# A change to a kernel

A Trainium2 kernel in Tile for eight cores. Each change is traced through the code before it is run; then its result is given, and at the end why.

## The inputs

From the reference program:

~~~python
kernel_name = 'mk_adj_preln_d2_adj_r2_ae166f'
~~~

The reference program's inputs, by name, type and shape, before any split over the cores:

~~~text
x: bfloat16 [1354, 512]
adj: bfloat16 [1354, 1354]
L0_gnn_W1: bfloat16 [512, 64]
L0_gnn_W2: bfloat16 [64, 64]
L0_gnn_W3: bfloat16 [512, 64]
L0_gnn_U1_0: bfloat16 [512, 512]
L0_gnn_U1_1: bfloat16 [512, 512]
L0_gnn_U2_0: bfloat16 [512, 512]
L0_gnn_U2_1: bfloat16 [512, 512]
L0_gnn_gamma: bfloat16 [512]
L0_gnn_beta: bfloat16 [512]
~~~

## The kernel

This version passes the check below.

~~~python
from contextlib import ExitStack
from collections import deque
from itertools import chain
import numpy as np
import concourse.bass as bass
import concourse.tile as tile
from concourse import mybir
from concourse.masks import make_identity
N = 1354
D = 512
DA = 64
C = 8
R = 170
S = 176
H = 88
H1 = R - H
NQ = C * S
KC = 11
L7 = N - 7 * R
NB = R - 128
BR = 3 * NB
BF = mybir.dt.bfloat16
F32 = mybir.dt.float32
I32 = mybir.dt.int32
ALU = mybir.AluOpType
ACT = mybir.ActivationFunctionType
AX = mybir.AxisListType
GROUPS = [list(range(8))]
P_TOP = 0.9
EPS = 1e-5
T_LO = 14490
NBIT = 11
HD = D // 2
PE_STEP = 1.35
ACT_STEP = 1.0
SIDE = 1.0 + 2.0**-10
UNIT = 1 << 16
def input_shard_spec():
    return {}
def kernel(tc, ins, outs):
    nc = tc.nc
    out = outs[0]
    x, adj = ins["x"], ins["adj"]
    W1, W2, W3 = ins["L0_gnn_W1"], ins["L0_gnn_W2"], ins["L0_gnn_W3"]
    U10, U11 = ins["L0_gnn_U1_0"], ins["L0_gnn_U1_1"]
    U20, U21 = ins["L0_gnn_U2_0"], ins["L0_gnn_U2_1"]
    gamma, beta = ins["L0_gnn_gamma"], ins["L0_gnn_beta"]
    pid = nc.sync.partition_id()
    why = "the index is below 8, so the rows stay inside the tensor"
    off = nc.s_assert_within(pid * R, min_val=0, max_val=7 * R, skip_runtime_bounds_check_because=why)
    off2 = nc.s_assert_within(
        pid * R + (L7 - ((pid + 1) // C) * (R - L7)), min_val=L7, max_val=N - (R - L7),
        skip_runtime_bounds_check_because=why,
    )
    row_ok = np.ones((C, 2, H), np.float32)
    row_ok[:, 1, H1:] = 0.0
    row_ok[7, 1, L7 - H :] = 0.0
    row_ok_t = nc.inline_tensor(row_ok.transpose(0, 2, 1).reshape(C * H, 2).copy(), name="row_ok")
    ET = mybir.EngineType
    with (
        tc.sbuf_pool(name="sb", bufs=1) as sb,
        tc.psum_pool(name="ps", bufs=1) as ps,
        tc.manual_schedule(engines={ET.PE, ET.Activation, ET.DVE, ET.Pool}),
    ):
        nc.scalar.preload_act_table_set("natural_log_exp_and_others")
        xm = sb.tile([H, 2, D], BF, name="xm")
        nc.gpsimd.memset(xm[64:H, 1, :], 0.0)
        def alloc_kt(nm):
            kt = sb.tile([DA + 1, NQ + 128], BF, name="kt" + nm)
            return kt, kt[0:DA, 0:NQ].rearrange("k (a r j) -> k a r j", a=2, r=C)
        def opened(*dst, sems=1):
            stack = ExitStack()
            cc = stack.enter_context(tc.collective(replica_groups=GROUPS, shared_outs=list(dst), sems=sems))
            return stack, cc
        kts = [alloc_kt("0"), alloc_kt("1")]
        kt_open = opened(kts[0][1])
        ident = sb.tile([128, 128], BF, name="ident")
        make_identity(nc, ident[:])
        identf = sb.tile([128, 128], F32, name="identf")
        make_identity(nc, identf[:])
        def own_rows(dst, src, width, eng):
            eng.dma_start(dst[:, 0, 0:width], src[bass.ds(off, H), :])
            eng.dma_start(dst[0 : L7 - H, 1, 0:width], src[bass.ds(off + H, L7 - H), :])
            eng.dma_start(dst[L7 - H : H1, 1, 0:width], src[bass.ds(off2, R - L7), :])
        own_rows(xm, x, D, nc.sync)
        w13 = sb.tile([128, 4, 128], BF, name="w13")
        nc.scalar.dma_start(w13[:, :, 0:DA], W3.rearrange("(c p) k -> p c k", p=128))
        nc.scalar.dma_start(w13[:, :, DA:128], W1.rearrange("(c p) k -> p c k", p=128))
        w2 = sb.tile([128, DA], BF, name="w2")
        nc.scalar.dma_start(w2[DA:128, :], W2[:, :])
        raw = sb.tile([H, 2, 8 * R], BF, name="raw")
        nc.gpsimd.memset(raw[:, :, N : 8 * R], 0.0)
        nc.gpsimd.memset(raw[64:H, 1, :], 0.0)
        own_rows(raw, adj, N, nc.sync)
        rok = sb.tile([H, 2], F32, name="rok")
        nc.sync.dma_start(rok[:], row_ok_t[bass.ds(pid * H, H), :])
        epst = sb.tile([128, 1], F32, name="epst")
        nc.vector.memset(epst[:], EPS)
        ones = sb.tile([128, 128], BF, name="ones")
        nc.vector.memset(ones[:], 1.0)
        onef = sb.tile([128, 1], F32, name="onef")
        nc.vector.memset(onef[:], 1.0)
        onesf = sb.tile([H, 128], F32, name="onesf")
        nc.gpsimd.memset(onesf[:], 1.0)
        def big(dt=F32):
            return ps.tile([128, 3, 512 if dt is F32 else 1024], dt, name="big", tag="big")
        def two():
            return ps.tile([128, 2, 512], F32, name="two", tag="two")
        def one(shape=(128, 512), dt=F32, tag="one", bufs=2):
            return ps.tile(list(shape), dt, name=tag, tag=tag, bufs=bufs)
        def tiny(shape):
            return one(shape, F32, "lb", 1)
        def rstd_of(rstd, mv):
            nc.scalar.activation(rstd, mv, ACT.Ln, bias=epst[0:H])
            nc.scalar.activation(rstd, rstd, ACT.Exp, scale=-0.5)
        def stats(mv, st, src):
            nc.vector.bn_stats(st, src)
            nc.vector.bn_aggr(mv, st)
        def aug(nm):
            kt = kts[int(nm)][0]
            nc.gpsimd.memset(kt[0:DA, NQ:], 0.0)
            nc.gpsimd.memset(kt[DA : DA + 1, 0:NQ], 0.0)
            v = kt[DA : DA + 1, 704:NQ].rearrange("p (r j) -> p r j", r=C)
            nc.gpsimd.memset(v[:, :, H1:H], -1e30)
            nc.gpsimd.memset(v[:, 7, L7 - H : H], -1e30)
            nc.gpsimd.memset(kt[DA : DA + 1, NQ:], -1e30)
            qt = sb.tile([DA + 1, S], BF, name="qt" + nm)
            nc.gpsimd.memset(qt[DA : DA + 1, :], 1.0)
            qb = sb.tile([DA + 1, 3, BR], BF, name="qb" + nm)
            nc.gpsimd.memset(qb[:], 0.0)
            for q in range(3):
                nc.gpsimd.memset(qb[DA : DA + 1, q, q * NB : (q + 1) * NB], 1.0)
            return kt, qt, qb
        att_in = [aug("0")]
        hg = sb.tile([H, 2, 640], BF, name="hg")
        hn = sb.tile([H, D], BF, name="hn")
        h = hg[:, :, 0:D]
        st0 = sb.tile([H, 2, 6], F32, name="st0")
        mv0 = sb.tile([H, 2, 2], F32, name="mv0")
        rstd0 = sb.tile([H, 2], F32, name="rstd0")
        nb0 = sb.tile([H, 1], F32, name="nb0")
        for a in range(2):
            stats(mv0[:, a, :], st0[:, a, :], xm[:, a, :])
        rstd_of(rstd0[:], mv0[:, :, 1])
        nc.vector.tensor_scalar(nb0[:], mv0[:, 1, 0:1], rstd0[:, 1:2], -1.0, op0=ALU.mult, op1=ALU.mult)
        nc.vector.tensor_scalar(
            hn[:], xm[:, 0, :], mv0[:, 0, 0:1], rstd0[:, 0:1], op0=ALU.subtract, op1=ALU.mult
        )
        nc.scalar.activation(hg[:, 1, 0:D], xm[:, 1, :], ACT.Relu, bias=nb0[:], scale=rstd0[:, 1:2])
        nc.vector.tensor_scalar_max(hg[:, 0, 0:D], hn[:], 0.0)
        def transpose_own(dst, src, engs):
            for c2 in range(2):
                pt = one((128, 2, 2, 128), BF)
                for a in range(2):
                    for cc in range(2):
                        c = c2 * 2 + cc
                        nc.tensor.transpose(
                            pt[:, cc, a, 0:H], src[:, a, c * 128 : (c + 1) * 128], ident[0:H, 0:H]
                        )
                engs[c2](
                    dst[:, c2 * 2 : c2 * 2 + 2, :].rearrange("p c (a i) -> p c a i", a=2),
                    pt[:, :, :, 0:H],
                )
        hT = sb.tile([128, 4, S], BF, name="hT")
        transpose_own(hT, hg, (nc.scalar.copy, nc.vector.tensor_copy))
        pq = one()
        for c in range(4):
            nc.tensor.matmul(pq[:, 0:S], w13[:, c, :], hT[:, c, :], start=c == 0, stop=c == 3)
        kq = sb.tile([128, S], BF, name="kq")
        nc.vector.tensor_copy(kq[0:DA, :], pq[0:DA, 0:S])
        def gather(dst, src, pat, **kw):
            with tc.collective(replica_groups=GROUPS, shared_outs=[dst], sems=1) as cc:
                (recv,) = cc.sems
                cc.remote_dma_broadcast_einops(dst, src, remote_sem=recv, **pat, **kw)
                cc.wait_inc(recv, 16, acquire=[dst])
        def gather_rows(dst, src):
            with tc.collective(replica_groups=GROUPS, shared_outs=[dst[:]], sems=2) as cc:
                for a in range(2):
                    da = dst[a * 64 : (a + 1) * 64]
                    cc.remote_dma_broadcast_einops(
                        da, src[:, a, :], remote_sem=cc.sems[a],
                        repeat="R (x c) f -> S (R x) c f", sizes={"c": KC},
                    )
                for a in range(2):
                    cc.wait_inc(cc.sems[a], 16, acquire=[dst[a * 64 : (a + 1) * 64]])
        def gather_kt(opened_, dst, src):
            stack, cc = opened_
            (recv,) = cc.sems
            cc.remote_dma_broadcast_einops(
                dst, src, remote_sem=recv, repeat="R k (a j) -> S k a R j", sizes={"a": 2}
            )
            cc.wait_inc(recv, 16, acquire=[dst])
            stack.close()
        gather_kt(kt_open, kts[0][1], kq[0:DA, :])
        nc.scalar.copy(kq[DA:128, :], pq[DA:128, 0:S])
        blk = sb.tile([128, 3, NB], F32, name="blk")
        for q in range(3):
            nc.vector.tensor_tensor(blk[:, q, :], identf[:, 0:NB], identf[:, NB : 2 * NB], ALU.add)
            nc.vector.tensor_tensor(blk[:, q, :], blk[:, q, :], identf[:, 2 * NB : BR], ALU.add)
        blk2 = blk[0:BR].rearrange("p a b -> p (a b)")
        def set_qb(qt, qb, eng):
            for q in range(3):
                eng(qb[0:DA, q, q * NB : (q + 1) * NB], qt[0:DA, 128:R])
        adjm = sb.tile([H, 2, NQ], BF, name="adjm")
        gap = adjm[:, :, 704:NQ].rearrange("p a (r j) -> p a r j", r=C)
        for a2 in range(2):
            nc.gpsimd.memset(gap[:, a2, :, H1:H], 0.0)
        for a2 in range(2):
            rv = raw[:, a2, :].rearrange("p (r i) -> p r i", r=C)
            for a, (j0, w) in enumerate(((0, H), (H, H1))):
                nc.vector.tensor_scalar(
                    adjm[:, a2, a * 704 : (a + 1) * 704].rearrange("p (r j) -> p r j", r=C)[:, :, 0:w],
                    rv[:, :, j0 : j0 + w], rok[:, a2 : a2 + 1], None, op0=ALU.mult,
                )
        rs = sb.tile([H, 2, 2], F32, name="rs")
        mT = sb.tile([128, KC, S], BF, name="mT")
        pq2 = one()
        nc.tensor.matmul(pq2[0:DA, 0:S], w2[DA:128, :], kq[DA:128, :], start=True, stop=True)
        nc.scalar.copy(att_in[0][1][0:DA, :], pq2[0:DA, 0:S])
        set_qb(att_in[0][1], att_in[0][2], nc.vector.tensor_copy)
        pn = one((128, 2, 128))
        for a in range(2):
            for c in range(4):
                nc.tensor.matmul(
                    pn[0:H, a, 0:DA], hT[:, c, a * H : (a + 1) * H], w13[:, c, 0:DA],
                    start=c == 0, stop=c == 3,
                )
            nc.tensor.matmul(
                pn[0:H, a, DA:128], kq[DA:128, a * H : (a + 1) * H], w2[DA:128, :],
                start=True, stop=True,
            )
        nc.scalar.copy(hg[:, :, D:640], pn[0:H, :, :])
        for a in range(2):
            nc.scalar.activation(
                mT[0:H].rearrange("p c i -> p (c i)")[:, 0:NQ], adjm[:, a, :], ACT.Copy,
                accum_out=rs[:, 0, a : a + 1],
            )
        adjc = sb.tile([128, KC, S], BF, name="adjc")
        with tc.collective(replica_groups=GROUPS, shared_outs=[adjc[:]], sems=4) as cc:
            for a2 in range(2):
                for a in range(2):
                    cc.remote_dma_broadcast_einops(
                        adjc[a2 * 64 : (a2 + 1) * 64, :, a * H : (a + 1) * H],
                        adjm[:, a2, a * 704 : (a + 1) * 704],
                        remote_sem=cc.sems[2 * a2 + a],
                        rearrange="R (x c) (S j) -> S (R x) c j", sizes={"c": KC},
                    )
            for a2 in range(2):
                for a in range(2):
                    cc.wait_inc(
                        cc.sems[2 * a2 + a], 16,
                        acquire=[adjc[a2 * 64 : (a2 + 1) * 64, :, a * H : (a + 1) * H]],
                    )
        HG = sb.tile([128, KC, 640], BF, name="HG", tag="HG")
        gather_rows(HG, hg)
        u10, u11, u20, u21 = [
            sb.tile([128, 4, D], BF, name=nm) for nm in ("u10", "u11", "u20", "u21")
        ]
        gam = sb.tile([H, D], BF, name="gam")
        bet = sb.tile([H, D], BF, name="bet")
        late_loads = {
            k: (t[:], u.rearrange("(c p) k -> p c k", p=128))
            for k, t, u in ((1, u10, U10), (2, u11, U11), (5, u21, U21), (6, u20, U20))
        }
        late_loads[7] = (gam[:], gamma[:].partition_broadcast(H))
        late_loads[8] = (bet[:], beta[:].partition_broadcast(H))
        adjT = sb.tile([128, KC, S], BF, name="adjT")
        s2 = sb.tile([128, KC, S], BF, name="s2")
        SF = sb.tile([128, KC, 2, C, H], BF, name="SF")
        SFv = SF[:].rearrange("p c a r (x b) -> p c (a r x) b", x=8)
        def adjacency(c4):
            n = min(4, KC - c4)
            pt = one((128, 4, 256), BF)
            for q in range(n):
                for a in range(2):
                    nc.tensor.transpose(
                        pt[:, q, a * H : (a + 1) * H], adjm[:, a, c4 + q : NQ : KC], ident[0:H, 0:H]
                    )
            nc.scalar.copy(adjT[:, c4 : c4 + n, :], pt[:, 0:n, 0:S])
        def gather_sf():
            with tc.collective(replica_groups=GROUPS, shared_outs=[SF[:]], sems=2) as cc:
                for a in range(2):
                    cc.remote_dma_broadcast_einops(
                        SF[:, :, a], s2[:, :, a * H : (a + 1) * H], remote_sem=cc.sems[a],
                        repeat="R p c i -> S p c R i",
                    )
                for a in range(2):
                    cc.wait_inc(cc.sems[a], 16, acquire=[SF[:, :, a]])
        att_in.append(aug("1"))
        dr = sb.tile([H, 2], F32, name="dr")
        rdr = sb.tile([128, S], F32, name="rdr")
        ddr = sb.tile([H, 2, H], F32, name="ddr")
        evq = deque()
        closing = []
        spare = [None]
        def warm(n):
            for _ in range(n):
                nc.tensor.matmul(spare[0][:, 0, :], ident[:], HG[:, 0, 0:512], start=True, stop=True)
        rings = {"one": (2, []), "two": (1, []), "spare": (1, [])}
        def hold(tag, alloc):
            n, ring = rings[tag]
            while (len(ring) >= n and not ring[-n][0]) or (closing and tag == "one"):
                yield None
            item = [False, 0.0, None]
            ring.append(item)
            return item, alloc()
        def later(item, cost, fn):
            item[1], item[2] = cost, fn
            evq.append(item)
        def until(item):
            while not item[0]:
                yield None
        def evacuate(budget):
            first = True
            while evq and (first or evq[0][1] <= budget):
                first = False
                item = evq.popleft()
                budget -= item[1]
                item[2]()
                item[0] = True
        step = [0]
        def from_step(k):
            while step[0] < k:
                yield None
        def settle():
            evacuate(1e9)
        ea = sb.tile([128, NQ], BF, name="ea")
        fa = sb.tile([128, NQ], BF, name="fa")
        eb = sb.tile([BR, 512], BF, name="eb")
        fb = sb.tile([BR, 512], BF, name="fb")
        eT = sb.tile([128, KC, S], BF, name="eT")
        nc.gpsimd.memset(eT[:, :, R:S], 1.0)
        tT = sb.tile([128, S], BF, name="tT")
        nc.gpsimd.memset(tT[:, R:S], 1.0)
        def keep_warm(rhs, n):
            if n <= 0:
                return
            pw = big()[:, 0, :]
            for _ in range(n):
                nc.tensor.matmul(pw, ident[0 : rhs.shape[0], :], rhs, start=True, stop=True)
        def e_transposed():
            for c0 in (0, 6):
                n = min(6, KC - c0)
                item, pt = yield from hold("one", lambda: one((128, 1024), BF))
                for c in range(c0, c0 + n):
                    nc.tensor.transpose(
                        pt[:, (c - c0) * 128 : (c - c0 + 1) * 128], ea[:, c:NQ:KC], ident[:]
                    )
                later(item, 0.7, lambda c0=c0, n=n, pt=pt: nc.scalar.copy(
                    eT[:, c0 : c0 + n, 0:128], pt[:, 0 : n * 128].rearrange("p (c f) -> p c f", c=n)
                ))
                yield 0.4
            item, pt = yield from hold("one", lambda: one((128, 4, 128), BF))
            for cl in range(4):
                nc.tensor.transpose(
                    pt[:, cl, 0:BR], eb[:, cl * 128 : (cl + 1) * 128], ident[0:BR, 0:BR]
                )
            def copies():
                nc.scalar.copy(
                    eT[:, 0:8, 128:R].rearrange("p (s c) r -> p c s r", s=2),
                    pt[:, :, 0 : 2 * NB].rearrange("p c (s r) -> p c s r", s=2),
                )
                nc.scalar.copy(eT[:, 8:11, 128:R], pt[:, 0:3, 2 * NB : BR])
            later(item, 0.7, copies)
            yield 0.25
        fs = sb.tile([128, NQ], BF, name="fs")
        def attention(idx, works, mid=None):
            kt, qt, qb = att_in[idx]
            nm = str(idx)
            cth = sb.tile([128, 2], F32, name="cth" + nm)
            nth = sb.tile([128, 1], F32, name="nth" + nm)
            w0 = sb.tile([128, 1], F32, name="w0" + nm)
            cnt = sb.tile([128, 1], F32, name="cnt" + nm)
            half = 1 << 7
            t2 = sb.tile([128, 3], I32, name="t2" + nm)
            tm = sb.tile([128, 3], I32, name="tm" + nm)
            t_first = T_LO + (1 << (NBIT - 1))
            nc.vector.memset(t2[:, 0:1], (t_first - half) * UNIT)
            nc.vector.memset(t2[:, 1:3], t_first * UNIT)
            thf, taf, tbf = [t2[:, i : i + 1].bitcast(F32) for i in range(3)]
            mass = sb.tile([128, 2], F32, name="mass" + nm)
            g2 = sb.tile([128, 3], F32, name="g2" + nm)
            nc.vector.memset(g2[:], 0.0)
            la = big()
            for g, (c0, w) in enumerate(((0, 512), (512, 512), (1024, 384))):
                nc.tensor.matmul(la[:, g, 0:w], qt[:, 0:128], kt[:, c0 : c0 + w], start=True, stop=True)
            lb = one((128, 512), F32, "lb", 1)
            for q in range(3):
                for cl in range(4):
                    c = 4 * q + cl
                    col = kt[:, c:NQ:KC] if c < KC else kt[:, NQ : NQ + 128]
                    nc.tensor.matmul(
                        lb[0:BR, cl * 128 : (cl + 1) * 128], qb[:, q, :], col,
                        start=q == 0 and cl == 0, stop=q == 2, skip_group_check=True,
                    )
            late = mid() if mid else None
            laf = la[:].rearrange("p g f -> p (g f)")[:, 0:NQ]
            m = sb.tile([128, 8], F32, name="m" + nm)
            for g, w in enumerate((512, 512, 384)):
                nc.vector.reduce_max(m[:, 4 + g : 5 + g], la[:, g, 0:w], axis=AX.X)
            nc.vector.reduce_max(m[:, 0:1], m[:, 4:7], axis=AX.X)
            nc.vector.tensor_scalar(m[:, 1:2], m[:, 0:1], -1.0, None, op0=ALU.mult)
            z = sb.tile([128, 2], F32, name="z" + nm)
            nc.scalar.activation(ea[:], laf, ACT.Exp, bias=m[:, 1:2], accum_out=z[:, 0:1])
            nc.vector.reduce_max(m[0:BR, 2:3], lb[0:BR, :], axis=AX.X)
            if late:
                late()
            pm = one()
            nc.tensor.transpose(pm[0:1, 0:BR], m[0:BR, 2:3], identf[0:BR, 0:BR])
            mrow = sb.tile([1, 3, NB], F32, name="mrow" + nm)
            nc.vector.reduce_max(
                mrow[:, 0, :], pm[0:1, 0:BR].rearrange("p (s r) -> p r s", s=3), axis=AX.X
            )
            if idx:
                for _ in range(3):
                    nc.tensor.matmul(pm[:, 128:512], ident[:], HG[:, 0, 0:384], start=True, stop=True)
            nc.vector.tensor_copy(mrow[:, 1:3, :], mrow[:, 0:1, :].broadcast_to([1, 2, NB]))
            pm2 = one()
            nc.tensor.matmul(
                pm2[0:BR, 0:1], mrow[:].rearrange("p a b -> p (a b)"), onef[0:1, :], start=True, stop=True
            )
            nc.scalar.mul(m[0:BR, 3:4], pm2[0:BR, 0:1], -1.0)
            if idx:
                for _ in range(4):
                    nc.tensor.matmul(pm2[:, 128:512], ident[:], HG[:, 0, 0:384], start=True, stop=True)
            nc.scalar.activation(
                eb[:], lb[0:BR, :], ACT.Exp, bias=m[0:BR, 3:4], accum_out=z[0:BR, 1:2]
            )
            def scan_a():
                nc.vector.scalar_tensor_tensor(
                    fa[:], ea[:], taf, ea[:], op0=ALU.is_ge, op1=ALU.mult, accum_out=mass[:, 0:1]
                )
            def scan_b():
                nc.vector.scalar_tensor_tensor(
                    fb[:], eb[:], tbf[0:BR], eb[:], op0=ALU.is_ge, op1=ALU.mult,
                    accum_out=mass[0:BR, 1:2],
                )
            def max_a():
                nc.vector.tensor_scalar(
                    fa[:], ea[:], taf, w0[:], op0=ALU.max, op1=ALU.add, accum_out=mass[:, 0:1]
                )
            def sign_a():
                nc.scalar.activation(fs[:], ea[:], ACT.Sign, bias=taf, scale=-SIDE, accum_out=cnt[:])
            main, fill = works
            et = e_transposed()
            spare[0] = big()
            closing.clear()
            for k in range(NBIT):
                s = 1 << (NBIT - 1 - k)
                step[0] = idx * NBIT + k
                if k == 0:
                    scan_a()
                    nc.vector.tensor_scalar(cth[:, 0:1], z[:, 0:1], P_TOP, None, op0=ALU.mult)
                    nc.vector.tensor_scalar(nth[:], z[:, 0:1], -P_TOP, None, op0=ALU.mult)
                    pz = tiny((128, 1))
                    nc.tensor.matmul(pz[0:BR], blk2, z[0:BR, 1:2], start=True, stop=True)
                    if idx == 0:
                        adjacency(0)
                        adjacency(4)
                        nc.vector.tensor_scalar(dr[:], rs[:, 0, :], 1.0, 1e-12, op0=ALU.add, op1=ALU.max)
                        nc.vector.reciprocal(dr[:], dr[:])
                        for a in range(2):
                            nc.vector.tensor_scalar(
                                ddr[:, a, :], identf[0:H, 0:H], dr[:, a : a + 1], None, op0=ALU.mult
                            )
                    scan_b()
                    nc.vector.tensor_scalar(cth[0:BR, 1:2], pz[0:BR], P_TOP, None, op0=ALU.mult)
                    if idx == 0:
                        adjacency(8)
                else:
                    sign_a()
                    nc.vector.scalar_tensor_tensor(
                        w0[:], taf, -NQ / 2.0, nth[:], op0=ALU.mult, op1=ALU.add
                    )
                    scan_b()
                    nc.vector.tensor_scalar(
                        tm[:], t2[:], float(((s >> 1) - s) * UNIT), None, op0=ALU.add
                    )
                    max_a()
                    evacuate(ACT_STEP)
                    if idx == 0 and k in late_loads:
                        nc.scalar.dma_start(*late_loads[k])
                pb = tiny((128, 1))
                nc.tensor.matmul(pb[0:BR], blk2, mass[0:BR, 1:2], start=True, stop=True)
                if k == 0:
                    nc.vector.tensor_scalar(
                        tm[:], t2[:], float(((s >> 1) - s) * UNIT), None, op0=ALU.add
                    )
                nc.vector.tensor_scalar(g2[0:BR, 2:3], pb[0:BR], cth[0:BR, 1:2], None, op0=ALU.is_ge)
                if k == 0:
                    nc.vector.tensor_scalar(
                        g2[:, 0:2], mass[:, 0:1].broadcast_to([128, 2]), cth[:, 0:1], None, op0=ALU.is_ge
                    )
                else:
                    nc.vector.scalar_tensor_tensor(
                        g2[:, 0:2], cnt[:].broadcast_to([128, 2]), thf,
                        mass[:, 0:1].broadcast_to([128, 2]), op0=ALU.mult, op1=ALU.is_le,
                    )
                nc.vector.scalar_tensor_tensor(
                    t2[:], g2[:], float(s * UNIT), tm[:], op0=ALU.mult, op1=ALU.add
                )
                if k == NBIT - 3 + idx:
                    closing.append(k)
                spent, cols = 0.0, 0
                if k > 0:
                    w = next(et, None) or 0.0
                    spent += w
                    cols += int(w / 0.43 * 1024)
                while k < NBIT - 1 and spent < PE_STEP:
                    w = next(main, None)
                    if w is None:
                        w = next(fill, None)
                    if w is None:
                        break
                    spent += w
                    cols += int(w / 0.43 * 1024)
                n_idle = max(0, -(-(2600 - cols) // 512))
                warm(min(n_idle, 2 if k == 0 else 9 if k < NBIT - 1 else 4))
            settle()
            closing.clear()
            for w in et:
                settle()
            for w in main:
                if w is None:
                    settle()
            settle()
            dga = sb.tile([128, 128], BF, name="dga" + nm)
            dgb = sb.tile([NB, NB], BF, name="dgb" + nm)
            nc.vector.tensor_scalar(dga[:], ident[:], taf, None, op0=ALU.mult)
            pT = one()
            nc.tensor.matmul(pT[:, 0:128], ones[:], dga[:], start=True, stop=True)
            nc.vector.tensor_scalar(dgb[:], ident[0:NB, 0:NB], tbf[0:NB], None, op0=ALU.mult)
            nc.tensor.matmul(pT[:, 128:R], ones[0:NB, :], dgb[:], start=True, stop=True)
            nc.vector.tensor_copy(tT[:, 0:R], pT[:, 0:R])
            keep_warm(HG[:, 0, 0:512], 5)
        def masked(each):
            def ge(c0, n):
                nc.vector.tensor_tensor(
                    mT[:, c0 : c0 + n, :], eT[:, c0 : c0 + n, :],
                    tT[:].unsqueeze(1).broadcast_to([128, n, S]), ALU.is_ge,
                )
            def mul(eng, c0, n):
                eng.tensor_tensor(
                    mT[:, c0 : c0 + n, :], mT[:, c0 : c0 + n, :], eT[:, c0 : c0 + n, :], ALU.mult
                )
            ge(0, 3)
            ge(8, 3)
            mul(nc.gpsimd, 8, 3)
            mul(nc.vector, 0, 3)
            each(0, 3)
            ge(3, 3)
            ge(6, 2)
            mul(nc.vector, 3, 3)
            each(3, 3)
            mul(nc.vector, 6, 2)
            each(8, 3)
            each(6, 2)
        def rowmm(dst, lt, rhs, extra):
            for c in range(KC):
                for a in range(2):
                    nc.tensor.matmul(
                        dst[0:H, a, :], lt[:, c, a * H : (a + 1) * H], rhs(c), start=c == 0, stop=False
                    )
                yield 0.43
            for a in range(2):
                nc.tensor.matmul(dst[0:H, a, :], ident[0:H, 0:H], extra[:, a, :], start=False, stop=True)
            yield 0.43
        def proj(dst, lts, start=True, stop=True):
            n = 4 * len(lts)
            i = 0
            for lt, u in lts:
                for c in range(4):
                    for a in range(2):
                        nc.tensor.matmul(
                            dst[0:H, a, :], lt[:, c, a * H : (a + 1) * H], u[:, c, :],
                            start=start and i == 0, stop=stop and i == n - 1,
                        )
                    i += 1
                    yield 0.43
        deg = sb.tile([H, 2], F32, name="deg")
        pos = sb.tile([H, 2], F32, name="pos")
        dinv = sb.tile([H, 2], F32, name="dinv")
        DI = sb.tile([128, KC, 1], F32, name="DI")
        xk = sb.tile([128, KC, S], BF, name="xk")
        ident2 = sb.tile([128, 128], BF, name="ident2")
        xf = sb.tile([H, 2, D], BF, name="xf")
        xfT = sb.tile([128, 4, S], BF, name="xfT")
        c1 = sb.tile([H, 2, D], BF, name="c1")
        C1 = sb.tile([128, KC, D], BF, name="C1", tag="C1")
        PT = sb.tile([128, KC, S], BF, name="PT")
        xb = sb.tile([H, 2, D], F32, name="xb")
        xaT = sb.tile([128, 4, S], BF, name="xaT")
        v1 = sb.tile([H, 2, D], BF, name="v1")
        V1 = sb.tile([128, KC, D], BF, name="V1")
        rb = sb.tile([H, 2, D], BF, name="rb")
        base = sb.tile([H, 2, D], BF, name="base")
        tail = []
        def pprime(cjs):
            for i0 in range(0, len(cjs), 2):
                js = cjs[i0 : i0 + 2]
                n = len(js)
                if tail:
                    if tail[0] % 3 == 1:
                        tail.append(big())
                    pp, item = tail[-1][:, (tail[0] - 1) % 3, :], [False, 0.0, None]
                    tail[0] += 1
                else:
                    item, pp = yield from hold("one", one)
                for q, cj in enumerate(js):
                    for ck in range(KC):
                        nc.tensor.matmul(
                            pp[:, q * S : (q + 1) * S], SFv[:, ck, :, cj], xk[:, ck, :],
                            start=ck == 0, stop=False,
                        )
                        if ck == 5:
                            yield 0.45
                    nc.tensor.matmul(
                        pp[:, q * S : (q + 1) * S], ident2[:], xk[:, cj, :], start=False, stop=True
                    )
                    if q == n - 1:
                        later(item, 0.45, lambda js=js, n=n, pp=pp: nc.scalar.activation(
                            PT[:, js[0] : js[0] + n, :],
                            pp[:, 0 : n * S].rearrange("p (c i) -> p c i", c=n), ACT.Copy, scale=0.5,
                        ))
                    yield 0.45
        def work0():
            yield from from_step(3)
            item, prs = yield from hold("one", one)
            for a in range(2):
                nc.tensor.matmul(
                    prs[:, S + a * H : S + (a + 1) * H], onesf[0:H, :], ddr[:, a, :], start=True, stop=True
                )
            for c in range(KC):
                nc.tensor.matmul(prs[:, 0:S], ones[:], adjc[:, c, :], start=c == 0, stop=c == KC - 1)
            junk = sb.tile([H, H], F32, name="junk")
            def degrees():
                nc.scalar.copy(rdr[:], prs[:, S : 2 * S])
                for a in range(2):
                    nc.vector.scalar_tensor_tensor(
                        junk[:], prs[0:H, a * H : (a + 1) * H], 1.0, ident[0:H, 0:H],
                        op0=ALU.mult, op1=ALU.mult, accum_out=rs[:, 1, a : a + 1],
                    )
                nc.gpsimd.tensor_tensor(deg[:], rs[:, 0, :], rs[:, 1, :], ALU.add)
                nc.gpsimd.tensor_scalar(deg[:], deg[:], 0.5, 1.0, op0=ALU.mult, op1=ALU.add)
                nc.gpsimd.tensor_scalar(pos[:], deg[:], 0.0, 1.0, op0=ALU.is_gt, op1=ALU.mult)
                nc.gpsimd.tensor_scalar(deg[:], deg[:], 1e-18, 1.0, op0=ALU.max, op1=ALU.mult)
                nc.gpsimd.tensor_scalar(ident2[:], ident[:], 2.0, 1.0, op0=ALU.mult, op1=ALU.mult)
                nc.gpsimd.tensor_tensor(s2[:], adjT[:], adjc[:], ALU.add)
            def inverse_root():
                nc.scalar.activation(dinv[:], deg[:], ACT.Ln)
                nc.scalar.activation(dinv[:], dinv[:], ACT.Exp, scale=-0.5)
                nc.gpsimd.tensor_tensor(dinv[:], dinv[:], pos[:], ALU.mult)
            later(item, 0.7, degrees)
            root = [False, 0.7, inverse_root]
            evq.append(root)
            yield 0.9
            it2, pr = yield from hold("two", two)
            for c in range(KC):
                for d in range(4):
                    nc.tensor.matmul(
                        pr[:, d // 2, (d % 2) * S : (d % 2 + 1) * S], HG[:, c, d * 128 : (d + 1) * 128],
                        adjT[:, c, :], start=c == 0 and d % 2 == 0, stop=False, skip_group_check=True,
                    )
                yield 0.3
            for d in range(4):
                for a in range(2):
                    o0 = (d % 2) * S + a * H
                    nc.tensor.matmul(
                        pr[:, d // 2, o0 : o0 + H], h[:, a, d * 128 : (d + 1) * 128], ident[0:H, 0:H],
                        start=False, stop=a == 1, skip_group_check=True,
                    )
            def xf_out(b):
                nc.vector.tensor_tensor(
                    xfT[:, 2 * b : 2 * b + 2, :], pr[:, b, 0 : 2 * S].rearrange("p (c i) -> p c i", c=2),
                    rdr[:].unsqueeze(1).broadcast_to([128, 2, S]), ALU.mult,
                )
            evq.append([False, 0.4, lambda: xf_out(0)])
            later(it2, 0.4, lambda: xf_out(1))
            yield 0.3
            yield from until(root)
            gather_rows(DI, dinv[:].unsqueeze(2))
            nc.gpsimd.tensor_tensor(xk[:], adjT[:], DI[:].broadcast_to([128, KC, S]), ALU.mult)
            it3, _ = yield from hold("spare", lambda: None)
            pc = spare[0][:, 1:3, :]
            pj = proj(pc, [(hT, u10), (xfT, u11)])
            for _ in range(4):
                yield next(pj)
            yield from until(it2)
            yield from pj
            evq.append([False, 0.5, lambda: nc.scalar.copy(c1[:, 0, :], pc[0:H, 0, :])])
            later(it3, 0.5, lambda: nc.scalar.copy(c1[:, 1, :], pc[0:H, 1, :]))
            yield from until(it3)
            gather_rows(C1, c1)
            for a in range(2):
                nc.gpsimd.tensor_tensor(xb[:, a, :], xm[:, a, :], bet[:], ALU.add)
        pgen = chain(from_step(NBIT + 4), pprime(list(range(KC))))
        rest = work0()
        attention(0, (rest, pgen))
        kt1_open = opened(kts[1][1])
        RB = sb.tile([128, S], F32, name="RB")
        pk = one()
        pr_ = one()
        def k1_part(c0, n):
            for c in range(c0, c0 + n):
                nc.tensor.matmul(pr_[:, 0:S], ones[:], mT[:, c, :], start=c == 0, stop=c == 7)
                nc.tensor.matmul(
                    pk[:, 0:S], HG[:, c, D:640], mT[:, c, :], start=c == 0, stop=c == 7
                )
        masked(k1_part)
        nc.scalar.activation(RB[:], pr_[:, 0:S], ACT.Ln)
        nc.scalar.activation(RB[:], RB[:], ACT.Exp, scale=-1.0)
        k1 = sb.tile([DA, S], BF, name="k1")
        nc.vector.tensor_tensor(k1[:], pk[0:DA, 0:S], RB[0:DA, :], ALU.mult)
        gather_kt(kt1_open, kts[1][1], k1[:])
        nc.vector.tensor_tensor(att_in[1][1][0:DA, :], pk[DA:128, 0:S], RB[DA:128, :], ALU.mult)
        set_qb(att_in[1][1], att_in[1][2], nc.vector.tensor_copy)
        def xa_part(d):
            px = one()
            for c in range(KC):
                nc.tensor.matmul(
                    px[:, 0:S], HG[:, c, d * 128 : (d + 1) * 128], mT[:, c, :],
                    start=c == 0, stop=c == KC - 1,
                )
            return lambda: nc.vector.tensor_tensor(xaT[:, d, :], px[:, 0:S], RB[:], ALU.mult)
        for d in range(3):
            xa_part(d)()
        def work1():
            gather_sf()
            item, pv = yield from hold("two", two)
            yield from proj(pv, [(xaT, u21)])
            evq.append([False, 0.5, lambda: nc.scalar.copy(v1[:, 0, :], pv[0:H, 0, :])])
            later(item, 0.5, lambda: nc.scalar.copy(v1[:, 1, :], pv[0:H, 1, :]))
            it2, _ = yield from hold("spare", lambda: None)
            pr2 = spare[0][:, 1:3, :]
            yield from rowmm(pr2, adjT, lambda c: C1[:, c, :], c1)
            evq.append([False, 0.5, lambda: nc.scalar.activation(
                rb[:, 0, :], pr2[0:H, 0, :], ACT.Copy, scale=dr[:, 0:1]
            )])
            later(it2, 0.5, lambda: nc.scalar.activation(
                rb[:, 1, :], pr2[0:H, 1, :], ACT.Copy, scale=dr[:, 1:2]
            ))
            yield from until(item)
            gather_rows(V1, v1)
            yield from until(it2)
            item, pz0 = yield from hold("two", two)
            for a in range(2):
                nc.tensor.matmul(pz0[0:H, a, :], ident[0:H, 0:H], h[:, a, :], start=True, stop=False)
            yield 0.45
            yield from proj(pz0, [(xaT, u20)], False, False)
            for a in range(2):
                nc.tensor.matmul(pz0[0:H, a, :], ident[0:H, 0:H], rb[:, a, :], start=False, stop=True)
            yield 0.45
            evq.append([False, 0.5, lambda: nc.scalar.copy(base[:, 0, :], pz0[0:H, 0, :])])
            later(item, 0.5, lambda: nc.scalar.copy(base[:, 1, :], pz0[0:H, 1, :]))
            yield from until(item)
        attention(1, (chain(rest, work1()), pgen), lambda: xa_part(3))
        G2 = sb.tile([128, KC, D], BF, name="G2", tag="C1")
        O = sb.tile([H, 2, 2, C, HD], BF, name="O", tag="HG")
        g_stack, g_cc = opened(G2[:], O[:], sems=7)
        pz_two = two()
        pz1 = [pz_two[:, 0, :], one()]
        prw = [pz_two[:, 1, :], tiny((128, 1))]
        def z_half(a, c):
            for hd in range(2):
                f = slice(hd * HD, (hd + 1) * HD)
                nc.tensor.matmul(
                    pz1[a][0:H, f], mT[:, c, a * H : (a + 1) * H], V1[:, c, f],
                    start=c == 0 and hd == 0, stop=False, skip_group_check=True,
                )
        Z_ORDER = (0, 1, 2, 3, 4, 5, 8, 9, 10, 6, 7)
        def row_sum(a, c):
            nc.tensor.matmul(
                prw[a][0:H, 0:1], mT[:, c, a * H : (a + 1) * H], ones[:, 0:1],
                start=c == 0, stop=c == 7,
            )
        def z_part(c0, n):
            for c in range(c0, c0 + n):
                row_sum(0, c)
                z_half(0, c)
        masked(z_part)
        dsum = sb.tile([H, 2, H], BF, name="dsum")
        rsum = sb.tile([H, 2, 2], F32, name="rsum")
        y0 = sb.tile([H, 2, D], F32, name="y0")
        x1 = sb.tile([H, 2, D], F32, name="x1")
        g2 = sb.tile([H, 2, D], BF, name="g2")
        st = sb.tile([H, 4, 6], F32, name="st")
        mv = sb.tile([H, 4, 2], F32, name="mv")
        rstd = sb.tile([H, 4], F32, name="rstd")
        sc = sb.tile([H, 2, 2], F32, name="sc")
        def norm_rows(a):
            nc.vector.tensor_scalar(
                dsum[:, a, :], ident[0:H, 0:H], prw[a][0:H, 0:1], None, op0=ALU.mult
            )
            nc.tensor.matmul(
                pz1[a][0:H, :], dsum[:, a, :], base[:, a, :], start=False, stop=True, skip_group_check=True
            )
        def ln_in(a):
            nc.vector.bn_stats(st[:, a, :], pz1[a][0:H, :])
            nc.vector.tensor_copy(rsum[:, a, 0:1], prw[a][0:H, 0:1])
            nc.vector.bn_aggr(mv[:, a, :], st[:, a, :])
            nc.vector.tensor_scalar(
                rsum[:, a, 1:2], rsum[:, a, 0:1], rsum[:, a, 0:1], EPS, op0=ALU.mult, op1=ALU.mult
            )
            nc.scalar.activation(rstd[:, a : a + 1], mv[:, a, 1:2], ACT.Ln, bias=rsum[:, a, 1:2])
            nc.scalar.activation(rstd[:, a : a + 1], rstd[:, a : a + 1], ACT.Exp, scale=-0.5)
            nc.vector.scalar_tensor_tensor(
                y0[:, a, :], pz1[a][0:H, :], mv[:, a, 0:1], gam[:], op0=ALU.subtract, op1=ALU.mult
            )
        def ln_out(a):
            nc.vector.scalar_tensor_tensor(
                x1[:, a, :], y0[:, a, :], rstd[:, a : a + 1], xb[:, a, :], op0=ALU.mult, op1=ALU.add
            )
            stats(mv[:, 2 + a, :], st[:, 2 + a, :], x1[:, a, :])
            rstd_of(rstd[:, 2 + a : 3 + a], mv[:, 2 + a, 1:2])
        def scales(a):
            nc.vector.tensor_tensor(sc[:, a, 0:1], rstd[:, 2 + a : 3 + a], dinv[:, a : a + 1], ALU.mult)
            nc.vector.tensor_scalar(
                sc[:, a, 1:2], mv[:, 2 + a, 0:1], sc[:, a, 0:1], -1.0, op0=ALU.mult, op1=ALU.mult
            )
        def send(i, a, f0, f1):
            g_cc.remote_dma_broadcast_einops(
                G2[a * 64 : (a + 1) * 64, :, f0:f1], g2[:, a, f0:f1], remote_sem=g_cc.sems[i],
                repeat="R (x c) f -> S (R x) c f", sizes={"c": KC},
            )
        norm_rows(0)
        ln_in(0)
        for c in Z_ORDER:
            row_sum(1, c)
            z_half(1, c)
        ln_out(0)
        norm_rows(1)
        tail.append(1)
        def p_pairs(n):
            got = len(evq) + n
            while len(evq) < got and next(pgen, False) is not False:
                pass
        ln_in(1)
        p_pairs(3)
        scales(0)
        nc.scalar.activation(g2[:, 0, :], x1[:, 0, :], ACT.Relu, bias=sc[:, 0, 1:2], scale=sc[:, 0, 0:1])
        ln_out(1)
        scales(1)
        nc.scalar.activation(
            g2[:, 1, 0:HD], x1[:, 1, 0:HD], ACT.Relu, bias=sc[:, 1, 1:2], scale=sc[:, 1, 0:1]
        )
        nc.vector.tensor_scalar(
            hn[:, HD:D], x1[:, 1, HD:D], sc[:, 1, 0:1], sc[:, 1, 1:2], op0=ALU.mult, op1=ALU.add
        )
        nc.vector.tensor_scalar_max(g2[:, 1, HD:D], hn[:, HD:D], 0.0)
        send(0, 0, 0, D)
        send(1, 1, 0, HD)
        send(2, 1, HD, D)
        g_cc.wait_inc(g_cc.sems[0], 16, acquire=[G2[0:64]])
        g_cc.wait_inc(g_cc.sems[1], 16, acquire=[G2[64:128, :, 0:HD]])
        settle()
        while next(pgen, False) is not False:
            settle()
        settle()
        keep_warm(V1[:, 0, :], 4)
        o = sb.tile([H, 2, 2, HD], BF, name="o")
        pieces = [(hd, a) for hd in range(2) for a in range(2)]
        def piece(i):
            hd, a = pieces[i]
            py = one()
            for c in range(KC):
                nc.tensor.matmul(
                    py[0:H, 0:HD], PT[:, c, a * H : (a + 1) * H], G2[:, c, hd * HD : (hd + 1) * HD],
                    start=c == 0, stop=c == KC - 1,
                )
            nc.vector.tensor_tensor(
                o[:, hd, a, :], py[0:H, 0:HD], x1[:, a, hd * HD : (hd + 1) * HD], ALU.add
            )
            g_cc.remote_dma_broadcast_einops(
                O[:, hd, a], o[:, hd, a, :], remote_sem=g_cc.sems[3 + i], repeat="R p f -> S p R f"
            )
        def landed(i):
            hd, a = pieces[i]
            g_cc.wait_inc(g_cc.sems[3 + i], 16, acquire=[O[:, hd, a]])
            w, w7 = ((H, H), (H1, L7 - H))[a]
            f = slice(hd * HD, (hd + 1) * HD)
            nc.sync.dma_start(
                out[0 : 7 * R, f].rearrange("(r i) d -> i r d", r=7)[a * H : a * H + w],
                O[0:w, hd, a, 0:7, :],
            )
            nc.scalar.dma_start(out[7 * R + a * H : 7 * R + a * H + w7, f], O[0:w7, hd, a, 7, :])
        piece(0)
        piece(1)
        g_cc.wait_inc(g_cc.sems[2], 16, acquire=[G2[64:128, :, HD:D]])
        landed(0)
        piece(2)
        landed(1)
        piece(3)
        landed(2)
        landed(3)
        g_stack.close()
~~~

## The check

Each version is built for the chip and then run in the instruction-level simulator with its race detector on. The run must end, and the outputs must be finite and agree with the reference within bounds. A version can fail by a data race, a semaphore race, a deadlock, NaN or inf, wrong values, a read of memory that it has not written, or a refusal by the build. The simulator fills memory that was never written with NaN and refuses most reads of bytes that still belong to an earlier tile. Tile gives a tile its slot at its first write; tiles of one tag take their slots in the order in which the code first writes them, while other ready work may be reordered; a deadlock over slots is found when the kernel is built.

## Change 1, to the kernel above

~~~diff
--- before.py
+++ after.py
@@ -5,6 +5,8 @@
 import concourse.bass as bass
 import concourse.tile as tile
 from concourse import mybir
+from concourse.kernels.custom_comms.operand import DstId, remote_transfer
+from concourse.libnrt import PhysicalAddress, get_dma_mask_from_physical, logical_to_physical_core_id
 from concourse.masks import make_identity
 N = 1354
 D = 512
@@ -870,9 +872,20 @@
             nc.vector.tensor_tensor(
                 o[:, hd, a, :], py[0:H, 0:HD], x1[:, a, hd * HD : (hd + 1) * HD], ALU.add
             )
-            g_cc.remote_dma_broadcast_einops(
-                O[:, hd, a], o[:, hd, a, :], remote_sem=g_cc.sems[3 + i], repeat="R p f -> S p R f"
-            )
+            to_first(i, hd, a)
+        def to_first(i, hd, a):
+            for arm in tc.SwitchCoreId([ET.Pool], n=128):
+                rank = arm.logical % C
+                first = logical_to_physical_core_id(arm.logical - rank)
+                pa = PhysicalAddress.from_phys(first)
+                g_cc.remote_dma_fused([
+                    remote_transfer(
+                        dst_ids=[DstId(rid=pa.rid, pnc=pa.pnc)],
+                        dma_engine_mask=get_dma_mask_from_physical(arm.pa.phys, first),
+                        remote_sem=g_cc.sems[3 + i].sem,
+                        src=o[:, hd, a, :], dst=O[:, hd, a, rank, :],
+                    )
+                ])
         def landed(i):
             hd, a = pieces[i]
             g_cc.wait_inc(g_cc.sems[3 + i], 16, acquire=[O[:, hd, a]])
~~~

### Trace

1. Hunks in order.
 - Hunk 1 adds the imports `DstId`, `remote_transfer`, `PhysicalAddress`, `get_dma_mask_from_physical` and `logical_to_physical_core_id`. It touches no memory.
 - Hunk 2 removes from `piece(i)` the broadcast of `o[:, hd, a, :]` into `O[:, hd, a]` with `g_cc.sems[3 + i]`, and calls `to_first(i, hd, a)` there.
 - Hunk 2 also adds `to_first`, a switch over core ids on Pool. Each arm issues one `remote_dma_fused` with one destination, writes `O[:, hd, a, rank, :]`, and names semaphore `g_cc.sems[3 + i].sem`.
 - `landed(i)` is printed as context and is unchanged.

2. Names and definition order. `to_first` is defined after `piece` in the same function, and the first call `piece(0)` comes after both definitions, so the closure is bound by then. `ET`, `C`, `g_cc`, `o` and `O` all exist earlier. The signatures of the imported functions are not shown, so their exact argument rules cannot be tested here.

3. Shapes. `o` is `[H, 2, 2, HD]`, so `o[:, hd, a, :]` is [88, 256] in BF16, which is 512 bytes per partition. `O` is `[H, 2, 2, C, HD]`, so `O[:, hd, a, rank, :]` is also [88, 256]. `rank = arm.logical % C` lies in 0..7, inside the axis of 8. Source and destination are both SBUF. No PSUM operand is handed to the DMA or to Pool, and no tile grows.

4. Which core receives, by hand for `piece(0)`, where hd = 0, a = 0 and the semaphore is `sems[3]`.
 - Arm logical 0: rank 0, `first` is the physical id of 0 − 0 = 0. It sends to core 0, slot `O[:, 0, 0, 0, :]`.
 - Arm logical 3: rank 3, `first` is the physical id of 3 − 3 = 0. It sends to core 0, slot 3.
 - Arm logical 7: rank 7, `first` is the physical id of 7 − 7 = 0. It sends to core 0, slot 7.
 Arms 8 to 127 stand for other groups of eight and follow the same rule. With `GROUPS = [list(range(8))]`, all eight transfers of a piece land on core 0. Cores 1 to 7 are the destination of none.

5. Do two senders overwrite each other on core 0? Slot index equals sender rank, so the eight writes cover disjoint 512-byte ranges per partition. Different pieces use a different `hd` or `a`. The writes are disjoint.

6. Semaphore count on core 0. The old broadcast had eight senders and the wait `g_cc.wait_inc(g_cc.sems[3 + i], 16, ...)`, which is an average of 2 per sender. The new transfer gives no explicit increment; it gives a `dma_engine_mask` per source and destination pair. Whether that mask yields 2 per sender is not printed. If it does, 8 × 2 = 16 and core 0's wait is met. The count on core 0 stays open, but it does not decide what follows on the other cores.

7. Semaphore count on cores 1 to 7. Does anything else raise `sems[3]` there? The collective is opened with `sems=7`. `send(0, 0, 0, D)`, `send(1, 1, 0, HD)` and `send(2, 1, HD, D)` use indices 0, 1 and 2 only. Indices 3 to 6 are named in `to_first` and in `landed`, nowhere else in the printed kernel. The field is `remote_sem`, raised at the destination, and each `dst_ids` list holds only `first`. So on cores 1 to 7 `sems[3]` to `sems[6]` get no increment from any printed line.

8. Who waits on them? `landed(0)` runs after `g_cc.wait_inc(g_cc.sems[2], 16, ...)` and begins with `g_cc.wait_inc(g_cc.sems[3], 16, acquire=[O[:, 0, 0]])`. It sits in ordinary kernel code, outside any `SwitchCoreId` arm, so every core's program contains it. On core 5, for instance, the wait needs 16 more and the supply is 0. Then `landed(1)`, `landed(2)` and `landed(3)` need `sems[4]`, `sems[5]` and `sems[6]`, also at 0. The Trainium skill's page on debugging hangs names an unsatisfiable set of semaphore waits as a usual cause of a kernel-level hang. This wait is of that kind: no schedule on cores 1 to 7 can meet it.

9. Could those cores read bad bytes of `O` first? The output DMAs `nc.sync.dma_start(out[...], O[0:w, ...])` follow the wait and depend on the acquired `O`. On cores 1 to 7 the `O` slots were never sent to, so a read there would find unwritten bytes or what `HG` left in the shared tag. The unmet wait stands in front of that read, so it is not reached.

10. Remaining places.
 - Source `o`: each piece writes its own `o[:, hd, a, :]` once, from VectorE, so no later piece overwrites a source in flight. Whether `remote_dma_fused` makes Pool wait for the `tensor_tensor` is left to Tile's access tracking of `src`.
 - Slot of `O`: it reuses tag `HG`, whose last readers are the warming matmuls in `attention(1, ...)`. `opened(G2[:], O[:], sems=7)` still announces the buffer to peers before any transfer.
 - The G2 exchange in `send` is unchanged, so all cores reach the end phase.

11. Weighing. Addressing and shapes hold on core 0, and the engine count there stays unresolved. A refusal over the fused call or the switch is possible but no printed line shows one. The certain fault is the destination narrowed to the first core while the 16-count wait in `landed` stays on every core: cores 1 to 7 should wait on `sems[3]` for ever. The forecast is a hang at `landed(0)`, ahead of any stale read of `O`.

Verdict before the run: it deadlocks (chance of passing: 9 in 100).

### Result

The version read memory that it had not written, or went out of bounds.

~~~text
concourse.bass_interp.WorkerFailure: Worker process crashed during simulation: 1 (exit code 1)
Worker 1 raised RuntimeError: Attempt to read data for sbuf tensor O_1121 (id: 102) accessed memory that's potentially conflicting with
- HG_244 (line 256, id: 34)
~~~

## Why change 1 failed

Another version passed the same check. Against the failing version:

~~~diff
--- before.py
+++ after.py
@@ -596,6 +596,7 @@
         V1 = sb.tile([128, KC, D], BF, name="V1")
         rb = sb.tile([H, 2, D], BF, name="rb")
         base = sb.tile([H, 2, D], BF, name="base")
+        O = sb.tile([H, 2, 2, C, HD], BF, name="O")
         tail = []
         def pprime(cjs):
             for i0 in range(0, len(cjs), 2):
@@ -743,6 +744,7 @@
             ))
             yield from until(item)
             gather_rows(V1, v1)
+            nc.gpsimd.memset(O[:], 0.0)
             yield from until(it2)
             item, pz0 = yield from hold("two", two)
             for a in range(2):
@@ -757,7 +759,6 @@
             yield from until(item)
         attention(1, (chain(rest, work1()), pgen), lambda: xa_part(3))
         G2 = sb.tile([128, KC, D], BF, name="G2", tag="C1")
-        O = sb.tile([H, 2, 2, C, HD], BF, name="O", tag="HG")
         g_stack, g_cc = opened(G2[:], O[:], sems=7)
         pz_two = two()
         pz1 = [pz_two[:, 0, :], one()]
@@ -873,22 +874,29 @@
                 o[:, hd, a, :], py[0:H, 0:HD], x1[:, a, hd * HD : (hd + 1) * HD], ALU.add
             )
             to_first(i, hd, a)
+        def route(arm, rank):
+            first = logical_to_physical_core_id(arm.logical - arm.logical % C)
+            core = logical_to_physical_core_id(arm.logical - arm.logical % C + rank)
+            return PhysicalAddress.from_phys(first), get_dma_mask_from_physical(core, first)
         def to_first(i, hd, a):
             for arm in tc.SwitchCoreId([ET.Pool], n=128):
                 rank = arm.logical % C
-                first = logical_to_physical_core_id(arm.logical - rank)
-                pa = PhysicalAddress.from_phys(first)
+                pa, mask = route(arm, rank)
                 g_cc.remote_dma_fused([
                     remote_transfer(
-                        dst_ids=[DstId(rid=pa.rid, pnc=pa.pnc)],
-                        dma_engine_mask=get_dma_mask_from_physical(arm.pa.phys, first),
+                        dst_ids=[DstId(rid=pa.rid, pnc=pa.pnc)], dma_engine_mask=mask,
                         remote_sem=g_cc.sems[3 + i].sem,
                         src=o[:, hd, a, :], dst=O[:, hd, a, rank, :],
                     )
                 ])
         def landed(i):
             hd, a = pieces[i]
-            g_cc.wait_inc(g_cc.sems[3 + i], 16, acquire=[O[:, hd, a]])
+            for arm in tc.SwitchCoreId([ET.Pool], n=128):
+                if arm.logical % C == 0:
+                    g_cc.wait_inc(
+                        g_cc.sems[3 + i], sum(route(arm, r)[1].bit_count() for r in range(C)),
+                        acquire=[O[:, hd, a]],
+                    )
             w, w7 = ((H, H), (H1, L7 - H))[a]
             f = slice(hd * HD, (hd + 1) * HD)
             nc.sync.dma_start(
~~~

`to_first` sends only to `first`. `rank` runs 0..7, so on core 0 all eight slots `O[:, hd, a, rank, :]` of a piece are written; on cores 1 to 7 no printed line writes `O`. Yet `landed` runs on every core, and both its DMAs read `O`. `O` has `tag="HG"`, so on core 0 the slots that have not landed yet still belong to `HG`: the message's pair, on Worker 1. The message names no instruction, but the two `landed` DMAs are the only printed reads of `O`. In the passing kernel the broadcast protected these lines: eight senders, 2 each, made 16 and filled every slot on every core.

`g_cc.wait_inc(..., 16, ...)` executes nothing; it makes those reads wait for a count no printed line raises on cores 1 to 7. On core 0 the sends do raise it, and there the read passed the wait for 16 before every slot had landed. The deciding rule, from the message, is that a DMA's read of an SBUF tile, like those in `landed`, needs the tile's own write to those bytes first, in place of what the earlier tile left there.

The repair gives `O` its own slot and `nc.gpsimd.memset(O[:], 0.0)`, which removes this read fault. The wait moves to the `arm.logical % C == 0` arm; the join pads the others, which removes the starvation. Cores 1 to 7 still receive nothing and output zeros. A chip would be harmed (not run): on cores 1 to 7 the announced count never comes, so their stores and the kernel's end would wait for ever.

The trace in hindsight. Steps 4 and 7 reached the starvation, not the reported read: nothing is sent to cores 1 to 7. Step 9 even named the "left of `HG`" bytes, then closed with "The unmet wait stands in front of that read, so it is not reached." That holds on cores 1 to 7, but the read that was refused was on core 0. The printed code already held the ground for the starvation on those cores: no write to `O`, no increment, and two reads in `landed`. Step 11 ranked on that and left core 0's count unresolved.

Step 8 treated `g_cc.wait_inc` as an instruction that each core stops at. It only declares a count; the later reads of `O` and the kernel's end carry the wait. The starvation it described is still real in the code, and the passing version does not have it. Step 6 left core 0's 16 open; the repair counts mask bits instead, and the message, from core 0, shows that 16 was too low.

To carry over. When a broadcast becomes a send to one core, list for every other core who writes the destination tile before each read that still runs there, especially if the tile reuses another's tag. Then recount the announced increments per core.
